# Reordering the start-up of the adapter chain: per-index load semaphores, an earlier second input load, and hoisted transposes of the last layer's weights

A Trainium2 kernel in raw Bass, reviewed for correctness before it was run.

## The reference

~~~python
import numpy as np
import jax
import jax.numpy as jnp
def _softmax(x, axis=-1):
    return jax.nn.softmax(x, axis=axis)
def _gelu(x):
    return jax.nn.gelu(x, approximate=True)
def _silu(x):
    return jax.nn.silu(x)
def _sigmoid(x):
    return jax.nn.sigmoid(x)
def _layernorm(x, axis=-1, eps=1e-05):
    m = jnp.mean(x, axis=axis, keepdims=True)
    v = jnp.var(x, axis=axis, keepdims=True)
    return (x - m) / jnp.sqrt(v + eps)
def _scatter_add(tgt, idx, src, axis=0):
    return tgt.at[idx].add(src)
def _segment_sum(src, seg, n):
    return jax.ops.segment_sum(src, seg, n)
kernel_name = 'mk_cond_resid_d4_seqx_r8_a96619'
def setup_inputs(seed: int=0):
    np.random.seed(seed)
    _w = jnp.asarray
    def _rec_inputs():
        import jax
        import jax.numpy as jnp
        _rk = jax.random.key(seed)
        x = -0.000125 + 0.9999 * jax.random.normal(jax.random.fold_in(_rk, 1), (8, 128, 512), jnp.float32)
        _lenS = 128 - jax.random.randint(jax.random.fold_in(_rk, 7), (8,), 0, max(1, 128 // 4) + 1, jnp.int32)
        _lenS2 = 128 - jax.random.randint(jax.random.fold_in(_rk, 8), (8,), 0, max(1, 128 // 4) + 1, jnp.int32)
        itok_B_6_15 = jax.random.randint(jax.random.fold_in(_rk, 11), (8,), 6, 16, jnp.int32)
        itok_B_3_7 = jax.random.randint(jax.random.fold_in(_rk, 12), (8,), 3, 8, jnp.int32)
        itok_B_1_14 = jax.random.randint(jax.random.fold_in(_rk, 13), (8,), 1, 15, jnp.int32)
        condB_coeff = 0.00219231 + 0.0100837 * jax.random.normal(jax.random.fold_in(_rk, 14), (8,), jnp.float32)
        _validS = jnp.arange(128)[None, :] < _lenS[:, None]
        _validS2 = jnp.arange(128)[None, :] < _lenS2[:, None]
        _causal = jnp.tril(jnp.ones((128, 128), dtype=bool))
        mask_Bx4096x4096_ik1 = jnp.where(jnp.ones((8, 512, 512), dtype=bool), 1, 0).astype(jnp.int32)
        return (x, itok_B_6_15, itok_B_3_7, itok_B_1_14, condB_coeff, mask_Bx4096x4096_ik1)
    x, itok_B_6_15, itok_B_3_7, itok_B_1_14, condB_coeff, mask_Bx4096x4096_ik1 = _rec_inputs()
    def _L0_cond_setup():
        import jax, jax.numpy as jnp
        import numpy as np
        B, S, D_IN, D_OUT = (4, 256, 512, 512)
        RANK, MAX_LORAS = (16, 32)
        key = jax.random.key(seed)
        ks = jax.random.split(key, 6)
        x = jax.random.normal(ks[0], (B, S, D_IN), dtype=jnp.float32)
        adapter_ids = jax.random.randint(ks[1], (B,), 0, MAX_LORAS)
        base_weight = jax.random.normal(ks[2], (D_OUT, D_IN), dtype=jnp.float32) * D_IN ** (-0.5)
        base_bias = jax.random.normal(ks[3], (D_OUT,), dtype=jnp.float32) * 0.01
        lora_A_w = jax.random.normal(ks[4], (MAX_LORAS, RANK, D_IN), dtype=jnp.float32) * D_IN ** (-0.5)
        lora_B_w = jax.random.normal(ks[5], (MAX_LORAS, D_OUT, RANK), dtype=jnp.float32) * RANK ** (-0.5)
        return {'x': x, 'adapter_ids': adapter_ids, 'base_weight': base_weight, 'base_bias': base_bias, 'lora_A_w': lora_A_w, 'lora_B_w': lora_B_w}
    _L0_cond_all = _L0_cond_setup()
    _L0_cond_in = {k: v for k, v in _L0_cond_all.items() if k in ('base_weight', 'base_bias', 'lora_A_w', 'lora_B_w')}
    del _L0_cond_all
    def _L1_cond_setup():
        import jax, jax.numpy as jnp
        import numpy as np
        MAX_LORAS, OUT, IN = (8, 512, 512)
        B, S = (4, 256)
        key = jax.random.key(seed)
        k1, k2, k3 = jax.random.split(key, 3)
        x = jax.random.normal(k1, (B, S, IN), dtype=jnp.float32)
        weight = jax.random.normal(k2, (MAX_LORAS, OUT, IN), dtype=jnp.float32) * 0.02
        adapter_ids = jax.random.randint(k3, (B,), 0, MAX_LORAS, dtype=jnp.int32)
        return {'x': x, 'weight': weight, 'adapter_ids': adapter_ids}
    _L1_cond_all = _L1_cond_setup()
    _L1_cond_in = {k: v for k, v in _L1_cond_all.items() if k in ('weight',)}
    del _L1_cond_all
    def _L2_cond_setup():
        import jax, jax.numpy as jnp
        import numpy as np
        B, S, D_IN = (8, 256, 512)
        A, D_OUT = (16, 512)
        key = jax.random.key(seed)
        k1, k2, k3 = jax.random.split(key, 3)
        x = jax.random.normal(k1, (B, S, D_IN), dtype=jnp.float32)
        weight = jax.random.normal(k2, (A, D_OUT, D_IN), dtype=jnp.float32) * 0.02
        adapter_ids = jax.random.randint(k3, (B,), 0, A, dtype=jnp.int64)
        return {'x': x, 'weight': weight, 'adapter_ids': adapter_ids}
    _L2_cond_all = _L2_cond_setup()
    _L2_cond_in = {k: v for k, v in _L2_cond_all.items() if k in ('weight',)}
    del _L2_cond_all
    def _L3_cond_setup():
        import jax, jax.numpy as jnp
        import numpy as np
        B, S, D_IN, D_OUT = (4, 64, 512, 512)
        key = jax.random.key(seed)
        k1, k2, k3, k4, k5 = jax.random.split(key, 5)
        hidden_states = jax.random.normal(k1, (B, S, D_IN), dtype=jnp.float32)
        W = jax.random.normal(k2, (D_OUT, D_IN), dtype=jnp.float32) * 0.02
        b = jax.random.normal(k3, (D_OUT,), dtype=jnp.float32) * 0.02
        coeff = jax.random.normal(k4, (B,), dtype=jnp.float32) * 0.01
        mask = jax.random.randint(k5, (B, D_IN, D_OUT), 0, 2, dtype=jnp.int32)
        return {'hidden_states': hidden_states, 'W': W, 'b': b, 'coeff': coeff, 'mask': mask}
    _L3_cond_all = _L3_cond_setup()
    _L3_cond_in = {k: v for k, v in _L3_cond_all.items() if k in ('W', 'b')}
    del _L3_cond_all
    return {'x': x, 'itok_B_6_15': itok_B_6_15, 'itok_B_3_7': itok_B_3_7, 'itok_B_1_14': itok_B_1_14, 'condB_coeff': condB_coeff, 'mask_Bx4096x4096_ik1': mask_Bx4096x4096_ik1, 'L0_cond_base_weight': _L0_cond_in['base_weight'], 'L0_cond_base_bias': _L0_cond_in['base_bias'], 'L0_cond_lora_A_w': _L0_cond_in['lora_A_w'], 'L0_cond_lora_B_w': _L0_cond_in['lora_B_w'], 'L1_cond_weight': _L1_cond_in['weight'], 'L2_cond_weight': _L2_cond_in['weight'], 'L3_cond_W': _L3_cond_in['W'], 'L3_cond_b': _L3_cond_in['b']}
def reference(x, itok_B_6_15, itok_B_3_7, itok_B_1_14, condB_coeff, mask_Bx4096x4096_ik1, L0_cond_base_weight, L0_cond_base_bias, L0_cond_lora_A_w, L0_cond_lora_B_w, L1_cond_weight, L2_cond_weight, L3_cond_W, L3_cond_b):
    import jax
    import jax.numpy as jnp
    def _L0_cond_ref(x, adapter_ids, base_weight, base_bias, lora_A_w, lora_B_w):
        import jax, jax.numpy as jnp
        import numpy as np
        B, S, D_IN, D_OUT = (4, 256, 512, 512)
        RANK, MAX_LORAS = (16, 32)
        result = jnp.einsum('bsd,od->bso', x, base_weight) + base_bias
        A = lora_A_w[adapter_ids]
        Bw = lora_B_w[adapter_ids]
        h = jnp.einsum('bsd,brd->bsr', x, A)
        lora_out = jnp.einsum('bsr,bor->bso', h, Bw)
        result = result + lora_out
        return result.astype(x.dtype)
    def _L1_cond_ref(x, weight, adapter_ids):
        import jax, jax.numpy as jnp
        import numpy as np
        MAX_LORAS, OUT, IN = (8, 512, 512)
        B, S = (4, 256)
        w = weight[adapter_ids]
        return jnp.einsum('bsi,boi->bso', x, w)
    def _L2_cond_ref(x, weight, adapter_ids):
        import jax, jax.numpy as jnp
        import numpy as np
        B, S, D_IN = (8, 256, 512)
        A, D_OUT = (16, 512)
        w = weight[adapter_ids]
        return jnp.einsum('bij,bkj->bik', x, w)
    def _L3_cond_ref(hidden_states, W, b, coeff, mask):
        import jax, jax.numpy as jnp
        import numpy as np
        B, S, D_IN, D_OUT = (4, 64, 512, 512)
        output = jnp.einsum('bsi,oi->bso', hidden_states, W) + b
        sign = (2 * mask - 1).astype(hidden_states.dtype)
        diff = jnp.einsum('bsi,bio->bso', hidden_states, sign)
        return output + diff * coeff[:, None, None]
    x = x + _L0_cond_ref(x, itok_B_6_15, L0_cond_base_weight, L0_cond_base_bias, L0_cond_lora_A_w, L0_cond_lora_B_w)
    x = x + _L1_cond_ref(x, L1_cond_weight, itok_B_3_7)
    x = x + _L2_cond_ref(x, L2_cond_weight, itok_B_1_14)
    x = x + _L3_cond_ref(x, L3_cond_W, L3_cond_b, condB_coeff, mask_Bx4096x4096_ik1)
    return x
_drawn_inputs = setup_inputs
def setup_inputs(seed=0):
    import zlib
    import numpy as np
    out = dict(_drawn_inputs(seed))
    spreads = {}
    factors = {'L0_cond_base_bias': 8.0, 'L3_cond_b': 7.066}
    for name, (base, spread) in spreads.items():
        noise = np.random.default_rng([zlib.crc32(name.encode()), seed]).standard_normal(out[name].shape)
        drawn = base * np.exp(spread * noise) if base else spread * noise
        out[name] = jnp.asarray(drawn.astype(out[name].dtype))
    for name, factor in factors.items():
        out[name] = (out[name] * factor).astype(out[name].dtype)
    return out
~~~

## The kernel before

This version passed the check below.

~~~python
from contextlib import ExitStack
import concourse.bass as bass
from concourse import mybir
ALU = mybir.AluOpType
ACT = mybir.ActivationFunctionType
F32 = mybir.dt.float32
F32R = mybir.dt.float32r
I32 = mybir.dt.int32
P = 128
Q = 32
def adapter_chain(nc, x, ids_lora, ids_w1, ids_w2, coeff, mask, base_w, base_b, lora_a, lora_b, w1, w2, w3, b3, out):
    NB, S, D = x.shape
    C = D // P
    R = lora_a.shape[1]
    KB = D // Q
    assert S == P and D == P * C and 2 * R == Q and R * C <= P
    ctx = ExitStack()
    with ctx:
        def sb(name, shape, dt=F32):
            return ctx.enter_context(nc.sbuf_tensor(name, shape, dt))
        def ps(name, shape):
            return ctx.enter_context(nc.psum_tensor(name, shape, F32))
        def sem(name):
            return ctx.enter_context(nc.semaphore(name))
        ident = sb("ident", [P, P])
        ids = sb("ids", [1, 3 * NB], I32)
        coeff_all = sb("coeff_all", [P, NB])
        bias_rows = sb("bias_rows", [2, D])
        bias_hi = sb("bias_hi", [2, D], F32R)
        bias_lo = sb("bias_lo", [2, D], F32R)
        ones2 = sb("ones2", [2, P], F32R)
        bias3 = sb("bias3", [2, D], F32R)
        base_raw = sb("base_raw", [P, C, D])
        w3_raw = sb("w3_raw", [P, C, D])
        base_hi = sb("base_hi", [P, C, D], F32R)
        base_lo = sb("base_lo", [P, C, D], F32R)
        w3_hi = sb("w3_hi", [P, C, D], F32R)
        w3_lo = sb("w3_lo", [P, C, D], F32R)
        w1_raw = sb("w1_raw", [P, KB, P])
        w2_raw = sb("w2_raw", [P, KB, P])
        w1_t = sb("w1_t", [P, C, D])
        w2_t = sb("w2_t", [P, C, D])
        w1_hi = sb("w1_hi", [P, C, D], F32R)
        w1_lo = sb("w1_lo", [P, C, D], F32R)
        w2_hi = sb("w2_hi", [P, C, D], F32R)
        w2_lo = sb("w2_lo", [P, C, D], F32R)
        mask_raw = sb("mask_raw", [P, C * D], I32)
        sign = sb("sign", [P, C, D], F32R)
        a_raw = sb("a_raw", [R, D])
        lora_at = sb("lora_at", [P, C, 3, 2 * R], F32R)
        b_raw = sb("b_raw", [3 * Q, KB, R])
        b_t = sb("b_t", [3 * Q, D])
        h_stack = sb("h_stack", [P, S], F32R)
        b_stack = sb("b_stack", [P, D], F32R)
        x_n = [sb(f"x{l}_n", [P, D]) for l in range(4)]
        x_hi = [sb(f"x{l}_hi", [P, C, S], F32R) for l in range(4)]
        x_lo = [sb(f"x{l}_lo", [P, C, S], F32R) for l in range(4)]
        diff = sb("diff", [P, D])
        y_n = sb("y_n", [P, D])
        ps_31 = ps("ps_31", [P, D])
        ps_sign = ps("ps_sign", [P, D])
        ps_20 = ps("ps_20", [P, D])
        ps_xt = [ps(f"ps_xt{k}", [P, C, S]) for k in range(2)]
        ps_lora = ps("ps_lora", [P, 512])
        ps_wt = [ps(f"ps_wt{k}", [P, C, P]) for k in range(2)]
        ps_h = ps_lora[0:3 * 2 * R, 0:S]
        ps_at = ps_lora[:, S:S + C * R].rearrange("p (c r) -> p c r", c=C)
        ids_ld = sem("ids_ld")
        coeff_ld = sem("coeff_ld")
        bias_ld = sem("bias_ld")
        bias_put = [sem(f"bias_put{k}") for k in range(2)]
        base_ld = [sem(f"base_ld{k}") for k in range(C)]
        w3_ld = sem("w3_ld")
        x_ld = sem("x_ld")
        a_ld = sem("a_ld")
        b_ld = sem("b_ld")
        w1_ld = sem("w1_ld")
        w2_ld = sem("w2_ld")
        mask_ld = sem("mask_ld")
        y_st = sem("y_st")
        ident_zero = sem("ident_zero")
        ident_ok = sem("ident_ok")
        ones_ok = sem("ones_ok")
        bias_hi_ok = sem("bias_hi_ok")
        bias_lo_ok = sem("bias_lo_ok")
        base_diag_ok = sem("base_diag_ok")
        w3_diag_ok = sem("w3_diag_ok")
        unit_tp = sem("unit_tp")
        unit_hi = sem("unit_hi")
        unit_lo = sem("unit_lo")
        x_tp = [sem(f"x{l}_tp") for l in range(4)]
        x_hi_ok = [sem(f"x{l}_hi_ok") for l in range(4)]
        x_lo_ok = [sem(f"x{l}_lo_ok") for l in range(4)]
        x_ok = [None] + [sem(f"x{l}_ok") for l in range(1, 4)]
        mm = [sem(f"mm{l}") for l in range(4)]
        mm_sign = sem("mm_sign")
        a_tp = sem("a_tp")
        a_hi_ok = sem("a_hi_ok")
        a_lo_ok = sem("a_lo_ok")
        h_mm = sem("h_mm")
        h_hi_ok = sem("h_hi_ok")
        h_lo_ok = sem("h_lo_ok")
        b_tp = sem("b_tp")
        b_hi_ok = sem("b_hi_ok")
        b_lo_ok = sem("b_lo_ok")
        w1_tp = sem("w1_tp")
        w2_tp = sem("w2_tp")
        w1_hi_ok = sem("w1_hi_ok")
        w2_hi_ok = sem("w2_hi_ok")
        w1_lo_ok = sem("w1_lo_ok")
        w2_lo_ok = sem("w2_lo_ok")
        sign_ok = sem("sign_ok")
        diff_ok = sem("diff_ok")
        y_ok = sem("y_ok")
        LOOP = (4, NB)
        BASE, W1, W2, W3 = range(0, 4 * C, C)
        WARM_UP = 8
        def before(eng, s, n):
            if not isinstance(n, int) or n > 0:
                eng.wait_ge(s, n)
        def spare(l, b):
            return 3 - l if isinstance(b, int) and (l, b) in ((0, 1), (3, NB - 1)) else l
        halves = [(h * C // 2, (h + 1) * C // 2) for h in range(2)]
        unit_bank = [ps_wt[0][:], ps_wt[1][:], ps_sign[:].rearrange("p (c o) -> p c o", c=C)]
        block = ctx.enter_context(nc.Block())
        @block.sync
        def _(sp):
            def index(k, b, count):
                return sp.value_load(ids[0:1, bass.ds(b + k * NB, 1)], min_val=0, max_val=count - 1)
            def load_x(b):
                before(sp, x_tp[0], b)
                sp.dma_start(x_n[0][:], x[bass.ds(b, 1)].rearrange("a s d -> (a s) d")).then_inc(x_ld, 16)
            def load_lora(b):
                i = index(0, b, lora_a.shape[0])
                before(sp, a_tp, b)
                sp.dma_start(a_raw[:], lora_a[bass.ds(i, 1)].rearrange("a r d -> (a r) d")).then_inc(a_ld, 16)
                before(sp, b_tp, b)
                for q in range(3):
                    sp.dma_start(b_raw[q * Q:(q + 1) * Q],
                                 lora_b[bass.ds(i, 1)].rearrange("a (p k) r -> (a p) k r", k=KB)).then_inc(b_ld, 16)
            def load_first(dst, weights, k, s):
                i = index(k, 0, weights.shape[0])
                sp.dma_start(dst[:].rearrange("p k j -> p (k j)").rearrange("p (n i) -> p n i", i=D),
                             weights[bass.ds(i, 1)].rearrange("a (n p) i -> (a p) n i", p=P)).then_inc(s, 16)
            def load_adapter(dst, weights, k, b, tp, s):
                i = index(k, b, weights.shape[0])
                if isinstance(b, int) and b == 1:
                    sp.wait_ge(unit_tp, (W1, W2)[k - 1] + C)
                else:
                    sp.wait_ge(tp, (b - 1) * C)
                for q in range(P // Q):
                    src = weights[bass.ds(i, 1), :, q * P:(q + 1) * P]
                    sp.dma_start(dst[q * Q:(q + 1) * Q], src.rearrange("a (k r) i -> (a r) k i", r=Q)).then_inc(s, 16)
            def load_mask(b):
                before(sp, sign_ok, b)
                sp.dma_start(mask_raw[:], mask[bass.ds(b, 1)].rearrange("a (p c) o -> (a p) (c o)", c=C)).then_inc(mask_ld, 16)
            def store_y(b):
                sp.wait_ge(y_ok, b + 1)
                sp.dma_start(out[bass.ds(b, 1)].rearrange("a s d -> (a s) d"), y_n[:]).then_inc(y_st, 16)
            def step(t):
                load_x(t)
                load_lora(t)
                load_adapter(w1_raw, w1, 1, t, w1_tp, w1_ld)
                load_adapter(w2_raw, w2, 2, t, w2_tp, w2_ld)
                if not isinstance(t, int) or t >= 3:
                    store_y(t - 3)
                load_mask(t - 1)
            load_x(0)
            for k in range(C):
                sp.dma_start(base_raw[:, k, :], base_w[k * P:(k + 1) * P, :]).then_inc(base_ld[k], 16)
            sp.wait_ge(ids_ld, 3 * 16)
            load_lora(0)
            load_first(w1_raw, w1, 1, w1_ld)
            load_x(1)
            load_lora(1)
            load_first(w2_raw, w2, 2, w2_ld)
            load_adapter(w1_raw, w1, 1, 1, w1_tp, w1_ld)
            load_mask(0)
            sp.dma_start(w3_raw[:], w3.rearrange("(k p) i -> p k i", p=P)).then_inc(w3_ld, 16)
            load_adapter(w2_raw, w2, 2, 1, w2_tp, w2_ld)
            step(2)
            step(3)
            with sp.Fori(*LOOP) as t:
                step(t)
            store_y(NB - 3)
            load_mask(NB - 1)
            store_y(NB - 2)
            store_y(NB - 1)
            sp.wait_ge(y_st, 16 * NB)
        @block.gpsimd
        def _(pool):
            for k, v in enumerate((base_b, b3)):
                pool.dma_start(bias_rows[k:k + 1], v.rearrange("(a b) -> a b", a=1)).then_inc(bias_ld, 16)
            nc.gpsimd.memset(ident[:], 0.0).then_inc(ident_zero, 1)
            pool.wait_ge(ident_zero, 1)
            nc.gpsimd.affine_select(out=ident[:], in_=ident[:], compare_op=ALU.not_equal, fill=1.0, base=0,
                                    pattern=[[-1, P]], channel_multiplier=1).then_inc(ident_ok, 1)
            pool.wait_ge(ident_ok, 1)
            nc.gpsimd.memset(ones2[:].bitcast(F32), 1.0).then_inc(ones_ok, 1)
            pool.wait_ge(ones_ok, 1)
            nc.gpsimd.memset(h_stack[3 * Q:P].bitcast(F32), 1.0).then_inc(ones_ok, 1)
            pool.wait_ge(ones_ok, 2)
            pool.dma_start(coeff_all[:], coeff.rearrange("(a b) -> a b", a=1).broadcast_to([P, NB])).then_inc(coeff_ld, 16)
            def add_diag(raw, k, ok):
                v = raw[:, k, k * P:(k + 1) * P]
                nc.gpsimd.tensor_tensor(v, v, ident[:], ALU.add).then_inc(ok, 1)
                pool.wait_ge(ok, k + 1)
            def w1_rest(b, parts):
                for h in parts:
                    a, e = halves[h]
                    pool.wait_ge(w1_hi_ok, 2 * (b - 1) + h + 1)
                    nc.gpsimd.tensor_tensor(w1_lo[:, a:e], w1_t[:, a:e], w1_hi[:, a:e].bitcast(F32),
                                            ALU.subtract).then_inc(w1_lo_ok, 1)
            for k in range(C):
                pool.wait_ge(base_ld[k], 16)
                add_diag(base_raw, k, base_diag_ok)
            pool.wait_ge(bias_lo_ok, 1)
            for k, rows in enumerate((b_stack[3 * Q:3 * Q + 2], bias3[:])):
                for n, part in enumerate((bias_hi, bias_lo)):
                    pool.dma_start(rows[n:n + 1].bitcast(F32), part[k:k + 1].bitcast(F32)).then_inc(bias_put[k], 16)
            pool.wait_ge(w3_ld, 16)
            for k in range(C):
                add_diag(w3_raw, k, w3_diag_ok)
            w1_rest(1, [0])
            w1_rest(2, [0, 1])
            w1_rest(3, [0, 1])
            with pool.Fori(*LOOP) as t:
                w1_rest(t, [0, 1])
        @block.scalar
        def _(act):
            for k, v in enumerate((ids_lora, ids_w1, ids_w2)):
                act.dma_start(ids[:, k * NB:(k + 1) * NB], v.rearrange("(a b) -> a b", a=1)).then_inc(ids_ld, 16)
            def units_round(dst, n):
                for k in range(C):
                    act.wait_ge(unit_tp, n + k + 1)
                    nc.scalar.activation(dst[:, :, k * P:(k + 1) * P], unit_bank[(n + k) % 3],
                                         ACT.Copy).then_inc(unit_hi, 1)
            def x_round(l, b):
                act.wait_ge(x_tp[l], b + 1)
                if spare(l, b) == l:
                    before(act, mm[l], b)
                nc.scalar.activation(x_hi[spare(l, b)][:], ps_xt[1 - l % 2][:], ACT.Copy).then_inc(x_hi_ok[l], 1)
            def w_round(dst, src, b, tp, used, ok):
                for h, (a, e) in enumerate(halves):
                    act.wait_ge(tp, C * (b - 1) + e)
                    if h == 0:
                        act.wait_ge(used, b)
                    nc.scalar.activation(dst[:, a:e], src[:, a:e], ACT.Copy).then_inc(ok, 1)
            def w1_round(b):
                w_round(w1_hi, w1_t, b, w1_tp, mm[1], w1_hi_ok)
            def w2_round(b):
                w_round(w2_hi, w2_t, b, w2_tp, mm[2], w2_hi_ok)
            def a_round(b):
                act.wait_ge(a_tp, b + 1)
                before(act, h_mm, b)
                nc.scalar.activation(lora_at[:, :, :, 0:R], ps_at.unsqueeze(2).broadcast_to([P, C, 3, R]),
                                     ACT.Copy).then_inc(a_hi_ok, 1)
            def b_round(b):
                act.wait_ge(b_tp, b + 1)
                before(act, mm[0], b)
                nc.scalar.activation(b_stack[0:3 * Q], b_t[:], ACT.Copy).then_inc(b_hi_ok, 1)
            def h_round(b):
                act.wait_ge(h_mm, b + 1)
                nc.scalar.activation(h_stack[0:3 * Q], ps_h, ACT.Copy).then_inc(h_hi_ok, 1)
            def x1_out(b):
                act.wait_ge(mm[0], b + 1)
                before(act, x_ok[2], b)
                nc.scalar.activation(x_n[1][:], ps_20[:], ACT.Copy).then_inc(x_ok[1], 1)
            def signs(b):
                act.wait_ge(mask_ld, 16 * (b + 1))
                before(act, mm_sign, b)
                nc.scalar.activation(sign[:].rearrange("p c o -> p (c o)"), mask_raw[:], ACT.Copy,
                                     scale=2.0, bias=-1.0).then_inc(sign_ok, 1)
            def scale_diff(b):
                act.wait_ge(mm_sign, b + 1)
                before(act, y_ok, b)
                nc.scalar.activation(diff[:], ps_sign[:], ACT.Copy,
                                     scale=coeff_all[:, bass.ds(b, 1)]).then_inc(diff_ok, 1)
            def step(t):
                x_round(1, t - 1)
                scale_diff(t - 3)
                signs(t - 2)
                x_round(0, t)
                a_round(t)
                w2_round(t - 1)
                x_round(3, t - 2)
                b_round(t)
                h_round(t)
                w1_round(t)
                x1_out(t)
                x_round(2, t - 1)
            act.wait_ge(bias_ld, 2 * 16)
            nc.scalar.activation(bias_hi[:], bias_rows[:], ACT.Copy).then_inc(bias_hi_ok, 1)
            x_round(0, 0)
            units_round(base_hi, BASE)
            a_round(0)
            x_round(0, 1)
            b_round(0)
            h_round(0)
            x1_out(0)
            a_round(1)
            b_round(1)
            units_round(w1_hi, W1)
            h_round(1)
            x_round(1, 0)
            units_round(w2_hi, W2)
            x1_out(1)
            x_round(2, 0)
            x_round(1, 1)
            w1_round(1)
            x_round(0, 2)
            a_round(2)
            signs(0)
            units_round(w3_hi, W3)
            w2_round(1)
            x_round(3, 0)
            b_round(2)
            h_round(2)
            w1_round(2)
            x1_out(2)
            x_round(2, 1)
            act.wait_ge(coeff_ld, 16)
            step(3)
            with act.Fori(*LOOP) as t:
                step(t)
            x_round(1, NB - 1)
            scale_diff(NB - 3)
            signs(NB - 2)
            w2_round(NB - 1)
            x_round(3, NB - 2)
            x_round(2, NB - 1)
            scale_diff(NB - 2)
            signs(NB - 1)
            x_round(3, NB - 1)
            scale_diff(NB - 1)
        @block.vector
        def _(dve):
            def units_rest(lo, hi, n):
                for k in range(C):
                    dve.wait_ge(unit_hi, n + k + 1)
                    nc.vector.tensor_tensor(lo[:, :, k * P:(k + 1) * P], unit_bank[(n + k) % 3],
                                            hi[:, :, k * P:(k + 1) * P].bitcast(F32), ALU.subtract).then_inc(unit_lo, 1)
            def x_rest(l, b):
                dve.wait_ge(x_hi_ok[l], b + 1)
                nc.vector.tensor_tensor(x_lo[spare(l, b)][:], ps_xt[1 - l % 2][:], x_hi[spare(l, b)][:].bitcast(F32),
                                        ALU.subtract).then_inc(x_lo_ok[l], 1)
            def w_turn(dst, raw, b, ld, used, tp):
                dve.wait_ge(ld, 16 + 16 * (P // Q) * b)
                before(dve, used, 2 * (b - 1))
                for c in range(C):
                    nc.vector.transpose(dst[:, c, :].rearrange("p (k j) -> p k j", j=Q),
                                        raw[:].rearrange("p k (j c) -> p c k j", c=C)[:, c]).then_inc(tp, 1)
            def w1_turn(b):
                w_turn(w1_t, w1_raw, b, w1_ld, w1_lo_ok, w1_tp)
            def w2_turn(b):
                w_turn(w2_t, w2_raw, b, w2_ld, w2_lo_ok, w2_tp)
            def w_rest(lo, t_, hi, b, hi_ok, lo_ok, parts):
                for h in parts:
                    a, e = halves[h]
                    dve.wait_ge(hi_ok, 2 * (b - 1) + h + 1)
                    nc.vector.tensor_tensor(lo[:, a:e], t_[:, a:e], hi[:, a:e].bitcast(F32), ALU.subtract).then_inc(lo_ok, 1)
            def w2_rest(b):
                w_rest(w2_lo, w2_t, w2_hi, b, w2_hi_ok, w2_lo_ok, [0, 1])
            def a_rest(b):
                dve.wait_ge(a_hi_ok, b + 1)
                nc.vector.tensor_tensor(lora_at[:, :, :, R:2 * R], ps_at.unsqueeze(2).broadcast_to([P, C, 3, R]),
                                        lora_at[:, :, :, 0:R].bitcast(F32), ALU.subtract).then_inc(a_lo_ok, 1)
            def b_turn(b):
                dve.wait_ge(b_ld, 3 * 16 * (b + 1))
                before(dve, b_lo_ok, b)
                nc.vector.transpose(b_t[:].rearrange("q (p k) -> q k p", k=KB),
                                    b_raw[:].unsqueeze(2).broadcast_to([3 * Q, KB, 2, R])).then_inc(b_tp, 1)
            def b_rest(b):
                dve.wait_ge(b_hi_ok, b + 1)
                nc.vector.tensor_tensor(b_stack[2 * Q:3 * Q], b_t[2 * Q:3 * Q], b_stack[2 * Q:3 * Q].bitcast(F32),
                                        ALU.subtract).then_inc(b_lo_ok, 1)
            def h_rest(b):
                dve.wait_ge(h_hi_ok, b + 1)
                nc.vector.tensor_tensor(h_stack[Q:2 * Q], ps_h[Q:2 * Q], h_stack[Q:2 * Q].bitcast(F32),
                                        ALU.subtract).then_inc(h_lo_ok, 1)
            def x2_out(b):
                before(dve, x_ok[3], b)
                dve.wait_ge(mm[1], b + 1)
                nc.vector.tensor_tensor(x_n[2][:], ps_31[:], x_n[1][:], ALU.add).then_inc(x_ok[2], 1)
            def x3_out(b):
                dve.wait_ge(mm[2], b + 1)
                nc.vector.tensor_tensor(x_n[3][:], ps_20[:], x_n[2][:], ALU.add).then_inc(x_ok[3], 1)
            def y_out(b):
                dve.wait_ge(diff_ok, b + 1)
                dve.wait_ge(mm[3], b + 1)
                before(dve, y_st, 16 * b)
                nc.vector.tensor_tensor(y_n[:], ps_31[:], diff[:], ALU.add).then_inc(y_ok, 1)
            def step(t):
                w2_turn(t - 1)
                x_rest(1, t - 1)
                b_turn(t)
                y_out(t - 3)
                x3_out(t - 2)
                x_rest(0, t)
                a_rest(t)
                w1_turn(t)
                x2_out(t - 1)
                x_rest(3, t - 2)
                b_rest(t)
                h_rest(t)
                w2_rest(t - 1)
                x_rest(2, t - 1)
            dve.wait_ge(bias_hi_ok, 1)
            nc.vector.tensor_tensor(bias_lo[:], bias_rows[:], bias_hi[:].bitcast(F32), ALU.subtract).then_inc(bias_lo_ok, 1)
            x_rest(0, 0)
            units_rest(base_lo, base_hi, BASE)
            a_rest(0)
            b_turn(0)
            x_rest(0, 1)
            b_rest(0)
            h_rest(0)
            b_turn(1)
            a_rest(1)
            b_rest(1)
            units_rest(w1_lo, w1_hi, W1)
            h_rest(1)
            x_rest(1, 0)
            w1_turn(1)
            units_rest(w2_lo, w2_hi, W2)
            x2_out(0)
            x_rest(2, 0)
            x_rest(1, 1)
            w_rest(w1_lo, w1_t, w1_hi, 1, w1_hi_ok, w1_lo_ok, [1])
            w2_turn(1)
            x3_out(0)
            x_rest(0, 2)
            a_rest(2)
            b_turn(2)
            units_rest(w3_lo, w3_hi, W3)
            w1_turn(2)
            x2_out(1)
            x_rest(3, 0)
            b_rest(2)
            h_rest(2)
            w2_rest(1)
            x_rest(2, 1)
            step(3)
            with dve.Fori(*LOOP) as t:
                step(t)
            w2_turn(NB - 1)
            x_rest(1, NB - 1)
            y_out(NB - 3)
            x3_out(NB - 2)
            x_rest(3, NB - 2)
            x2_out(NB - 1)
            w2_rest(NB - 1)
            x_rest(2, NB - 1)
            x3_out(NB - 1)
            y_out(NB - 2)
            x_rest(3, NB - 1)
            y_out(NB - 1)
        @block.tensor
        def _(pe):
            def units_turn(raw, n, ready):
                for k in range(C):
                    pe.wait_ge(*ready(k))
                    before(pe, unit_lo, n + k - 2)
                    bank = unit_bank[(n + k) % 3]
                    for c in range(C):
                        last = nc.tensor.transpose(bank[:, c, :], raw[:, k, c:D:C], ident[:])
                    last.then_inc(unit_tp, 1)
            def x_turn(l, b):
                if l == 0:
                    pe.wait_ge(x_ld, 16 * (b + 1))
                else:
                    pe.wait_ge(x_ok[l], b + 1)
                if l == 0 and isinstance(b, int) and b == 1:
                    pe.wait_ge(x_lo_ok[0], 1)
                for c in range(C):
                    last = nc.tensor.transpose(ps_xt[1 - l % 2][:, c, :], x_n[l][:, c:D:C], ident[:])
                last.then_inc(x_tp[l], 1)
            def a_turn(b):
                if isinstance(b, int):
                    pe.wait_ge(a_ld, 16 * (b + 1))
                for c in range(C):
                    last = nc.tensor.transpose(ps_at[:, c, :], a_raw[:, c:D:C], ident[0:R, 0:R])
                last.then_inc(a_tp, 1)
            def products(dst, x, hi, lo, chunks=range(C), closes=True):
                for c in chunks:
                    nc.tensor.matmul(dst, x_hi[x][:, c], hi[:, c], start=(c == 0), stop=False)
                    nc.tensor.matmul(dst, x_hi[x][:, c], lo[:, c], start=False, stop=False)
                    last = nc.tensor.matmul(dst, x_lo[x][:, c], hi[:, c], start=False, stop=(closes and c == C - 1))
                return last
            def h_products(b):
                pe.wait_ge(x_lo_ok[0], b + 1)
                pe.wait_ge(a_lo_ok, b + 1)
                for c in range(C):
                    a = lora_at[:, c].rearrange("p n r -> p (n r)")
                    nc.tensor.matmul(ps_h, a, x_hi[spare(0, b)][:, c], start=(c == 0), stop=False)
                    last = nc.tensor.matmul(ps_h, a, x_lo[spare(0, b)][:, c], start=False, stop=(c == C - 1))
                last.then_inc(h_mm, 1)
            def layer0(b):
                products(ps_20[:], spare(0, b), base_hi, base_lo, closes=False)
                pe.wait_ge(h_lo_ok, b + 1)
                pe.wait_ge(b_lo_ok, b + 1)
                nc.tensor.matmul(ps_20[:], h_stack[0:3 * Q + 2], b_stack[0:3 * Q + 2],
                                 start=False, stop=True).then_inc(mm[0], 1)
            def layer1(b, between=None):
                pe.wait_ge(x_lo_ok[1], b + 1)
                if isinstance(b, int) and b == 0:
                    pe.wait_ge(unit_lo, W1 + C)
                else:
                    pe.wait_ge(w1_lo_ok, 2 * b)
                before(pe, y_ok, b - 1)
                products(ps_31[:], 1, w1_hi, w1_lo, range(0, C // 2))
                if between:
                    between()
                products(ps_31[:], 1, w1_hi, w1_lo, range(C // 2, C)).then_inc(mm[1], 1)
            def layer2(b):
                pe.wait_ge(x_lo_ok[2], b + 1)
                if isinstance(b, int) and b == 0:
                    pe.wait_ge(unit_lo, W2 + C)
                else:
                    pe.wait_ge(w2_lo_ok, 2 * b)
                products(ps_20[:], 2, w2_hi, w2_lo).then_inc(mm[2], 1)
            def layer3_signs(b):
                pe.wait_ge(x_lo_ok[3], b + 1)
                pe.wait_ge(sign_ok, b + 1)
                before(pe, diff_ok, b)
                for c in range(C):
                    nc.tensor.matmul(ps_sign[:], x_hi[spare(3, b)][:, c], sign[:, c], start=(c == 0), stop=False)
                    last = nc.tensor.matmul(ps_sign[:], x_lo[spare(3, b)][:, c], sign[:, c], start=False, stop=(c == C - 1))
                last.then_inc(mm_sign, 1)
            def layer3(b, chunks=range(C)):
                last = products(ps_31[:], spare(3, b), w3_hi, w3_lo, chunks, closes=False)
                if C - 1 in chunks:
                    nc.tensor.matmul(ps_31[:], ones2[:], bias3[:], start=False, stop=True).then_inc(mm[3], 1)
            def step(t):
                layer3_signs(t - 3)
                layer3(t - 3)
                x_turn(1, t - 1)
                layer2(t - 2)
                pe.wait_ge(a_ld, 16 * (t + 1))
                x_turn(0, t)
                a_turn(t)
                layer1(t - 1, lambda: x_turn(3, t - 2))
                h_products(t)
                layer0(t)
                x_turn(2, t - 1)
            pe.wait_ge(ident_ok, 1)
            for k in range(WARM_UP):
                nc.tensor.transpose(ps_31[:, 0:P], ident[:], ident[:])
            x_turn(0, 0)
            units_turn(base_raw, BASE, lambda k: (base_diag_ok, k + 1))
            a_turn(0)
            x_turn(0, 1)
            h_products(0)
            pe.wait_ge(unit_lo, BASE + C)
            pe.wait_ge(ones_ok, 2)
            pe.wait_ge(bias_put[0], 2 * 16)
            layer0(0)
            a_turn(1)
            units_turn(w1_raw[:].rearrange("p k j -> p (k j)").rearrange("p (n i) -> p n i", i=D), W1, lambda k: (w1_ld, 16))
            h_products(1)
            x_turn(1, 0)
            layer0(1)
            units_turn(w2_raw[:].rearrange("p k j -> p (k j)").rearrange("p (n i) -> p n i", i=D), W2, lambda k: (w2_ld, 16))
            layer1(0)
            x_turn(2, 0)
            x_turn(1, 1)
            layer2(0)
            x_turn(0, 2)
            a_turn(2)
            units_turn(w3_raw, W3, lambda k: (w3_diag_ok, k + 1))
            layer1(1, lambda: x_turn(3, 0))
            h_products(2)
            layer0(2)
            x_turn(2, 1)
            pe.wait_ge(unit_lo, W3 + C)
            pe.wait_ge(bias_put[1], 2 * 16)
            step(3)
            with pe.Fori(*LOOP) as t:
                step(t)
            layer3_signs(NB - 3)
            layer3(NB - 3)
            x_turn(1, NB - 1)
            layer2(NB - 2)
            layer1(NB - 1, lambda: x_turn(3, NB - 2))
            layer3_signs(NB - 2)
            x_turn(2, NB - 1)
            layer3(NB - 2, range(C // 2))
            layer2(NB - 1)
            layer3(NB - 2, range(C // 2, C - 1))
            x_turn(3, NB - 1)
            layer3(NB - 2, range(C - 1, C))
            layer3_signs(NB - 1)
            layer3(NB - 1)
_INS = ['x', 'itok_B_6_15', 'itok_B_3_7', 'itok_B_1_14', 'condB_coeff', 'mask_Bx4096x4096_ik1',
        'L0_cond_base_weight', 'L0_cond_base_bias', 'L0_cond_lora_A_w', 'L0_cond_lora_B_w',
        'L1_cond_weight', 'L2_cond_weight', 'L3_cond_W', 'L3_cond_b']
def kernel(**inputs):
    import numpy as _np
    import concourse.bacc as _bacc
    from concourse import mybir as _mybir
    from concourse.bass_utils import run_bass_kernel_spmd as _run
    nc = _bacc.Bacc("TRN2", target_bir_lowering=False, num_devices=1)
    arrays, args = {}, []
    for name in _INS:
        a = _np.ascontiguousarray(inputs[name])
        arrays[f"in_{name}_dram"] = a
        args.append(nc.dram_tensor(f"in_{name}_dram", a.shape, _mybir.dt.from_np(a.dtype), kind="ExternalInput").ap())
    shape = inputs['x'].shape
    args.append(nc.dram_tensor("out_0_dram", shape, _mybir.dt.from_np(_np.dtype('float32')), kind="ExternalOutput").ap())
    adapter_chain(nc, *args)
    r = _run(nc, [arrays], core_ids=[0])
    return r.results[0]["out_0_dram"]
~~~

## The change

The prologue is rearranged so that the engines wait less before the steady loop. The three index vectors get a semaphore each, so the first LoRA and adapter loads start as soon as their own indices land. The second batch row goes into the still unused `x_n[3]` instead of waiting for `x_n[0]` to be consumed. The w3 load and three of its four transposed units move earlier, LoRA products of row 0 come before the transposes of row 1, and a longer PE warm-up covers the load time.

~~~diff
--- before.py
+++ after.py
@@ -64,9 +64,9 @@
         ps_lora = ps("ps_lora", [P, 512])
         ps_wt = [ps(f"ps_wt{k}", [P, C, P]) for k in range(2)]
         ps_h = ps_lora[0:3 * 2 * R, 0:S]
         ps_at = ps_lora[:, S:S + C * R].rearrange("p (c r) -> p c r", c=C)
-        ids_ld = sem("ids_ld")
+        ids_ld = [sem(f"ids{k}_ld") for k in range(3)]
         coeff_ld = sem("coeff_ld")
         bias_ld = sem("bias_ld")
         bias_put = [sem(f"bias_put{k}") for k in range(2)]
         base_ld = [sem(f"base_ld{k}") for k in range(C)]
@@ -113,9 +113,9 @@
         diff_ok = sem("diff_ok")
         y_ok = sem("y_ok")
         LOOP = (4, NB)
         BASE, W1, W2, W3 = range(0, 4 * C, C)
-        WARM_UP = 8
+        WARM_UP = 12
         def before(eng, s, n):
             if not isinstance(n, int) or n > 0:
                 eng.wait_ge(s, n)
         def spare(l, b):
@@ -167,17 +167,19 @@
                 load_mask(t - 1)
             load_x(0)
             for k in range(C):
                 sp.dma_start(base_raw[:, k, :], base_w[k * P:(k + 1) * P, :]).then_inc(base_ld[k], 16)
-            sp.wait_ge(ids_ld, 3 * 16)
+            sp.wait_ge(ids_ld[0], 16)
             load_lora(0)
+            sp.wait_ge(ids_ld[1], 16)
             load_first(w1_raw, w1, 1, w1_ld)
-            load_x(1)
+            sp.dma_start(x_n[spare(0, 1)][:], x[1]).then_inc(x_ld, 16)
+            sp.wait_ge(ids_ld[2], 16)
+            load_first(w2_raw, w2, 2, w2_ld)
             load_lora(1)
-            load_first(w2_raw, w2, 2, w2_ld)
+            sp.dma_start(w3_raw[:], w3.rearrange("(k p) i -> p k i", p=P)).then_inc(w3_ld, 16)
+            load_mask(0)
             load_adapter(w1_raw, w1, 1, 1, w1_tp, w1_ld)
-            load_mask(0)
-            sp.dma_start(w3_raw[:], w3.rearrange("(k p) i -> p k i", p=P)).then_inc(w3_ld, 16)
             load_adapter(w2_raw, w2, 2, 1, w2_tp, w2_ld)
             step(2)
             step(3)
             with sp.Fori(*LOOP) as t:
@@ -188,14 +190,14 @@
             store_y(NB - 1)
             sp.wait_ge(y_st, 16 * NB)
         @block.gpsimd
         def _(pool):
-            for k, v in enumerate((base_b, b3)):
-                pool.dma_start(bias_rows[k:k + 1], v.rearrange("(a b) -> a b", a=1)).then_inc(bias_ld, 16)
             nc.gpsimd.memset(ident[:], 0.0).then_inc(ident_zero, 1)
             pool.wait_ge(ident_zero, 1)
             nc.gpsimd.affine_select(out=ident[:], in_=ident[:], compare_op=ALU.not_equal, fill=1.0, base=0,
                                     pattern=[[-1, P]], channel_multiplier=1).then_inc(ident_ok, 1)
+            for k, v in enumerate((base_b, b3)):
+                pool.dma_start(bias_rows[k:k + 1], v.rearrange("(a b) -> a b", a=1)).then_inc(bias_ld, 16)
             pool.wait_ge(ident_ok, 1)
             nc.gpsimd.memset(ones2[:].bitcast(F32), 1.0).then_inc(ones_ok, 1)
             pool.wait_ge(ones_ok, 1)
             nc.gpsimd.memset(h_stack[3 * Q:P].bitcast(F32), 1.0).then_inc(ones_ok, 1)
@@ -228,9 +230,9 @@
                 w1_rest(t, [0, 1])
         @block.scalar
         def _(act):
             for k, v in enumerate((ids_lora, ids_w1, ids_w2)):
-                act.dma_start(ids[:, k * NB:(k + 1) * NB], v.rearrange("(a b) -> a b", a=1)).then_inc(ids_ld, 16)
+                act.dma_start(ids[:, k * NB:(k + 1) * NB], v.rearrange("(a b) -> a b", a=1)).then_inc(ids_ld[k], 16)
             def units_round(dst, n):
                 for k in range(C):
                     act.wait_ge(unit_tp, n + k + 1)
                     nc.scalar.activation(dst[:, :, k * P:(k + 1) * P], unit_bank[(n + k) % 3],
@@ -293,11 +295,11 @@
             nc.scalar.activation(bias_hi[:], bias_rows[:], ACT.Copy).then_inc(bias_hi_ok, 1)
             x_round(0, 0)
             units_round(base_hi, BASE)
             a_round(0)
-            x_round(0, 1)
             b_round(0)
             h_round(0)
+            x_round(0, 1)
             x1_out(0)
             a_round(1)
             b_round(1)
             units_round(w1_hi, W1)
@@ -307,12 +309,12 @@
             x1_out(1)
             x_round(2, 0)
             x_round(1, 1)
             w1_round(1)
+            units_round(w3_hi, W3)
             x_round(0, 2)
             a_round(2)
             signs(0)
-            units_round(w3_hi, W3)
             w2_round(1)
             x_round(3, 0)
             b_round(2)
             h_round(2)
@@ -410,29 +412,29 @@
             x_rest(0, 0)
             units_rest(base_lo, base_hi, BASE)
             a_rest(0)
             b_turn(0)
-            x_rest(0, 1)
             b_rest(0)
             h_rest(0)
+            x_rest(0, 1)
             b_turn(1)
             a_rest(1)
             b_rest(1)
             units_rest(w1_lo, w1_hi, W1)
             h_rest(1)
             x_rest(1, 0)
+            units_rest(w2_lo, w2_hi, W2)
             w1_turn(1)
-            units_rest(w2_lo, w2_hi, W2)
             x2_out(0)
             x_rest(2, 0)
             x_rest(1, 1)
             w_rest(w1_lo, w1_t, w1_hi, 1, w1_hi_ok, w1_lo_ok, [1])
+            units_rest(w3_lo, w3_hi, W3)
             w2_turn(1)
             x3_out(0)
             x_rest(0, 2)
             a_rest(2)
             b_turn(2)
-            units_rest(w3_lo, w3_hi, W3)
             w1_turn(2)
             x2_out(1)
             x_rest(3, 0)
             b_rest(2)
@@ -455,10 +457,10 @@
             x_rest(3, NB - 1)
             y_out(NB - 1)
         @block.tensor
         def _(pe):
-            def units_turn(raw, n, ready):
-                for k in range(C):
+            def units_turn(raw, n, ready, units=range(C)):
+                for k in units:
                     pe.wait_ge(*ready(k))
                     before(pe, unit_lo, n + k - 2)
                     bank = unit_bank[(n + k) % 3]
                     for c in range(C):
@@ -468,12 +470,13 @@
                 if l == 0:
                     pe.wait_ge(x_ld, 16 * (b + 1))
                 else:
                     pe.wait_ge(x_ok[l], b + 1)
+                rows = spare(0, b) if l == 0 else l
                 if l == 0 and isinstance(b, int) and b == 1:
                     pe.wait_ge(x_lo_ok[0], 1)
                 for c in range(C):
-                    last = nc.tensor.transpose(ps_xt[1 - l % 2][:, c, :], x_n[l][:, c:D:C], ident[:])
+                    last = nc.tensor.transpose(ps_xt[1 - l % 2][:, c, :], x_n[rows][:, c:D:C], ident[:])
                 last.then_inc(x_tp[l], 1)
             def a_turn(b):
                 if isinstance(b, int):
                     pe.wait_ge(a_ld, 16 * (b + 1))
@@ -547,10 +550,10 @@
                 nc.tensor.transpose(ps_31[:, 0:P], ident[:], ident[:])
             x_turn(0, 0)
             units_turn(base_raw, BASE, lambda k: (base_diag_ok, k + 1))
             a_turn(0)
+            h_products(0)
             x_turn(0, 1)
-            h_products(0)
             pe.wait_ge(unit_lo, BASE + C)
             pe.wait_ge(ones_ok, 2)
             pe.wait_ge(bias_put[0], 2 * 16)
             layer0(0)
@@ -560,14 +563,15 @@
             x_turn(1, 0)
             layer0(1)
             units_turn(w2_raw[:].rearrange("p k j -> p (k j)").rearrange("p (n i) -> p n i", i=D), W2, lambda k: (w2_ld, 16))
             layer1(0)
+            units_turn(w3_raw, W3, lambda k: (w3_diag_ok, k + 1), range(0, C - 1))
             x_turn(2, 0)
             x_turn(1, 1)
             layer2(0)
             x_turn(0, 2)
             a_turn(2)
-            units_turn(w3_raw, W3, lambda k: (w3_diag_ok, k + 1))
+            units_turn(w3_raw, W3, lambda k: (w3_diag_ok, k + 1), range(C - 1, C))
             layer1(1, lambda: x_turn(3, 0))
             h_products(2)
             layer0(2)
             x_turn(2, 1)
~~~

## The check

The check is the build for the chip, then a run in the instruction-level simulator with its race detector on. The run must end, and the outputs must be finite and agree with the reference within bounds. The ways it can end:

A. it passes
B. a data race: two accesses to the same memory (SBUF, PSUM or DRAM) that nothing orders, a PSUM bank conflict among them
C. a semaphore race: a wait that different increments can meet, or an increment or clear that is not ordered with a wait and can change what the wait sees
D. deadlock or hang: instructions wait on each other for ever, whether the build finds the cycle, the simulator stops, or the run times out
E. NaN or inf turns up in an output or on the way
F. wrong values: finite, but they differ from the reference by more than the check allows
G. a read of memory that was never written or still holds another tile's data, or an access out of bounds
H. the build refuses the kernel: no space, an operand or instruction that the hardware rules do not allow, or a check of the builder such as low-precision accumulation
I. the chip stops the program with an error

## The review, before the run

Sizes: NB=8, C=4, P=128. Units are numbered base 0–3, w1 4–7, w2 8–11, w3 12–15.

**Second input load, `x_ld`.** This is the riskiest place. The old `load_x(1)` ran `before(sp, x_tp[0], b)`, so the DMA of row 1 was issued only after PE had passed `pe.wait_ge(x_ld, 16)` and transposed row 0.

The new line `sp.dma_start(x_n[spare(0, 1)][:], x[1]).then_inc(x_ld, 16)` has no such wait. Between the two x loads SP waits only on `ids_ld[0]` and `ids_ld[1]`, which come from the Activation queue. `load_lora(0)` and `load_first` wait for nothing on PE.

Both x DMAs may therefore be in flight on one semaphore while `x_turn(0, 0)` waits for 16. Each DMA spreads over 16 engines and adds 1 per engine, so 16 can be 12 from row 0 and 4 from row 1. PE would then read `x_n[0]` before it has fully landed. The Trainium skill's DMA page describes this case: two in-flight DMAs need a semaphore each, and completion is not FIFO per issuing engine. A shared SP queue does not close it.

Elsewhere the kernel avoids the pattern:
- `base_ld` and the new `ids_ld` have one semaphore per DMA.
- `b_ld` and each later adapter load wait for the whole sum.
- `a_ld`, `w1_ld` and `y_st` are gated by the consumer before the next DMA.

Row 2 is safe, because `load_x(2)` waits for `x_tp[0]` ≥ 2.

**`x_n[3]` as a spare.** Row 1 is read by `x_turn(0,1)` through `rows = spare(0, b)`. `x3_out(0)` overwrites it after `mm[2]` ≥ 1, and `layer2(0)` is later in PE order. Safe.

**Indices.** `load_lora(0)`, `load_first(w1)` and `load_first(w2)` each follow the wait for their own slice. All three waits precede every later index read. Safe.

**PSUM banks.**
- `ps_xt[1]`: row 1's transposes follow `h_products(0)`, which waits for `x_lo_ok[0]` ≥ 1. `x_turn(2,0)` follows `h_products(1)`, and `x_turn(0,2)` follows `layer2(0)`.
- `ps_xt[0]`: `x_turn(1,1)` follows `layer1(0)`, which waits for `x_lo_ok[1]` ≥ 1.
- `ps_lora`: `a_turn(1)` follows `layer0(0)`, which waits for `h_lo_ok` ≥ 1. `a_turn(2)` follows `layer0(1)`.
- `ps_20`: `layer2(0)` follows `x_turn(1,1)`, which waits for `x_ok[1]` ≥ 2.
- Unit banks: w3 units 0–3 wait for `unit_lo` ≥ 10, 11, 12, 13, each covering the previous user of that bank. `layer3_signs(0)` comes after `unit_lo` ≥ 16.

**Deadlock.** ACT runs all four w3 rounds before `x_round(0,2)`. PE issues `x_turn(0,2)`, `a_turn(2)` and then the fourth unit, and none of these waits for that ACT round.
- The fourth unit needs `unit_lo` ≥ 13. DVE reaches it after `x_rest(2,0)`, `x_rest(1,1)` and the w1 half, whose PE sources all precede it.
- `x_turn(2,0)` needs `x2_out(0)`, which sits behind `w1_turn(1)`. That needs only `unit_tp` ≥ 8 and SP loads.
- The w3 load needs `a_tp` ≥ 1 and `b_tp` ≥ 1, both early. No cycle found.

**Buffer reuse.** `w1_raw` and `w2_raw` are reloaded after `unit_tp` ≥ 8 and ≥ 12. `w1_hi` is overwritten after `mm[1]` ≥ 1. Safe.

**GpSimd and warm-up.** The bias DMAs do not touch `ident`, and `affine_select` still increments `ident_ok`. Twelve warm-ups write only `ps_31`, before any other use. Safe.

**Loops, shapes, numerics.** Loop bodies keep their counts, `x[1]` is [128, 512] like its target, and the arithmetic is unchanged.

**Least trusted:** the shared `x_ld`. Values may well come out right, since row 1 is queued behind nine other DMAs, but nothing orders its increments with the wait for 16. The remaining doubt is whether the detector accepts queue order.

A 0.23, B 0.06, C 0.65, D 0.02, E 0.005, F 0.01, G 0.01, H 0.01, I 0.005
Forecast: C.

## The result

The version failed with a semaphore race.

~~~text
SemaphoreRace: SP (I-90) increments semaphore 112:x_ld from 16 to 32 and is not ordered after PE (I-1087)'s wait for it >= 16, which can be met by SP (I-52) (incremented it to 16) and also by this update: on hardware the wait may pass after either.
~~~

## The repair

A later version passed the same check. Against the failing version:

~~~diff
--- before.py
+++ after.py
@@ -72,6 +72,7 @@
         base_ld = [sem(f"base_ld{k}") for k in range(C)]
         w3_ld = sem("w3_ld")
         x_ld = sem("x_ld")
+        x_spare_ld = sem("x_spare_ld")
         a_ld = sem("a_ld")
         b_ld = sem("b_ld")
         w1_ld = sem("w1_ld")
@@ -172,7 +173,7 @@
             load_lora(0)
             sp.wait_ge(ids_ld[1], 16)
             load_first(w1_raw, w1, 1, w1_ld)
-            sp.dma_start(x_n[spare(0, 1)][:], x[1]).then_inc(x_ld, 16)
+            sp.dma_start(x_n[spare(0, 1)][:], x[1]).then_inc(x_spare_ld, 16)
             sp.wait_ge(ids_ld[2], 16)
             load_first(w2_raw, w2, 2, w2_ld)
             load_lora(1)
@@ -467,10 +468,12 @@
                         last = nc.tensor.transpose(bank[:, c, :], raw[:, k, c:D:C], ident[:])
                     last.then_inc(unit_tp, 1)
             def x_turn(l, b):
-                if l == 0:
-                    pe.wait_ge(x_ld, 16 * (b + 1))
+                if l > 0:
+                    pe.wait_ge(x_ok[l], b + 1)
+                elif not isinstance(b, int) or b > 1:
+                    pe.wait_ge(x_ld, 16 * b)
                 else:
-                    pe.wait_ge(x_ok[l], b + 1)
+                    pe.wait_ge((x_ld, x_spare_ld)[b], 16)
                 rows = spare(0, b) if l == 0 else l
                 if l == 0 and isinstance(b, int) and b == 1:
                     pe.wait_ge(x_lo_ok[0], 1)
~~~

## Which parts matter

Each of these was run through the same check:

- only the part of the repair at lines 75 to 75 (from `a_ld = sem("a_ld")`) of the failing version: failed with a semaphore race, as before
- the repair without its part at lines 175 to 175 (from `sp.dma_start(x_n[spare(0, 1)][:], x[1]).then_inc(x_ld, 16)`) of the failing version: failed with a semaphore race, as before
- the repair without its part at lines 470 to 473 (from `if l == 0:`) of the failing version: deadlocked ("DeadlockException: Deadlock detected! / simulate(): machine quiescent with 13 timeline(s) still parked — deadlock: /   core 0 I-1128: parked on SemWait { wait: SyncWait { sync_type: semaphore, id: 112, ant_name: Some("x_ld"), wait_mode: sem_ge_imm, wait_value: Some(32), wait_reg: None }, receive_overhead_ns: 12 }")

## Why

The fault is the start-up line that loads row 1 early:

`sp.dma_start(x_n[spare(0, 1)][:], x[1]).then_inc(x_ld, 16)`

It replaced `load_x(1)`. That function first ran `before(sp, x_tp[0], b)`, so SP issued the second input load only after `x_tp[0]` reached 1. PE raises `x_tp[0]` on the last transpose of `x_turn(0, 0)`, after its wait `pe.wait_ge(x_ld, 16 * (b + 1))` for 16 has passed. The old wait therefore did two jobs. It protected `x_n[0]` from being overwritten, and it kept the second increment of `x_ld` behind PE's first wait.

Moving the destination to `x_n[3]` made the first job unnecessary, and the wait went with it. The second job was then done by nothing. Between the two x loads SP waits only for `ids_ld[0]` and `ids_ld[1]`. Those are raised by DMAs on the Activation queue, and none of them depends on PE.

The message follows by counting. `load_x(0)` takes `x_ld` from 0 to 16 (I-52). The spare load is the second increment and takes it from 16 to 32 (I-90). The only PE wait on `x_ld` for 16 is the one in `x_turn(0, 0)` (I-1087). No chain of waits puts that wait before the second increment, so either DMA may contribute to the 16. Both DMAs come from SP, and the checker did not accept that as an order.

The repair gives row 1 its own semaphore, and its parts depend on each other:

- `then_inc(x_spare_ld, 16)` takes the unordered increment off `x_ld`. With this part left out, the same race is reported.
- The new waits in `x_turn` match the new counts. Row 0 waits for `x_ld` ≥ 16, row 1 for `x_spare_ld` ≥ 16, and row b ≥ 2 for `x_ld` ≥ 16·b. `x_ld` is now raised by rows 0 and 2 to 7, which is 7 · 16 = 112, and row 7 waits for 16 · 7 = 112.
- The declaration of `x_spare_ld` alone changes nothing, and that run raced as before.

With the `x_turn` part left out, the run deadlocked on `x_ld` for 32. On PE, `x_turn(0, 1)` comes after `h_products(0)` and before the w1 `units_turn`. On SP, `load_adapter(w1_raw, w1, 1, 1, ...)` comes before `step(2)`, whose `load_x(2)` would be the next increment of `x_ld`. PE waits in `x_turn(0, 1)` for 32 while `x_ld` stands at 16. By the code, SP is held earlier, at `unit_tp` ≥ 8, which PE reaches only after `x_turn(0, 1)`.

This is a cure. `x_spare_ld` has one increment and one wait. The second increment of `x_ld` now comes from `load_x(2)`, which waits for `x_tp[0]` ≥ 2 and so comes after PE's wait for 16.

The rest of the change has nothing to do with the fault: the three `ids_ld` semaphores, the warm-up count, the moved bias loads, the reordered row 1 transposes and the split w3 units. The repair keeps all of it and passes. Restoring a wait for `x_tp[0]` ≥ 1 before the spare load should also order the increment, at the cost of the early load (not run).

The evidence does not show whether the failing version would have produced wrong numbers, since the run stopped at the race.

## On a chip

Yes, it could do harm: the Trainium skill's page "DMA: Bandwidth & Descriptors" says that each DMA engine posts its own increment and that two in-flight DMAs on one semaphore can let a wait pass before the first has fully landed, with stale partitions observed on trn2 in one test program. Here PE could transpose a partly loaded `x_n[0]`. How likely that is with nine DMAs queued between the two loads is not shown.

## The review in hindsight

The review was right, and the deciding step was comparing the new line with the function it replaced: "The old `load_x(1)` ran `before(sp, x_tp[0], b)`", while the new line "has no such wait". It then listed what SP waits for between the two loads and found nothing from PE. That is the missing order which the tool names.

It also ruled out the tempting excuse, that both DMAs leave the same queue, by appeal to the documented completion rule. It showed with 12 + 4 = 16 how the count could be met by a mixture. It kept the stated doubt, whether the detector accepts queue order, and gave A 0.23 for it. The run settles that doubt: the detector does not accept it.

Its clearances of `x_n[3]`, the PSUM banks, the w3 split and the deadlock question are consistent with the repaired version, which keeps those parts and passes.

## What to carry to other kernels

A wait placed before a DMA may guard the semaphore as well as the buffer. When a load moves to a spare buffer and its reuse wait is dropped, check whether the same wait also kept the DMA's increment behind an earlier wait on that semaphore. Issue from one queue does not order completions, so a DMA that can be in flight beside another, while a wait counts only the first, needs its own semaphore, or a wait before it that keeps its increment behind the earlier wait or behind the first DMA's completion, or the wait must count the whole sum. When one increment leaves a shared count, recompute every later wait on that count: here the unadjusted wait for 32 deadlocked.
